# A change to a kernel

A Trainium2 kernel in raw Bass. Each change is traced through the code before it is run; then its result is given, and at the end why.

## The inputs

The reference program's inputs, by name, type and shape:

~~~text
x: float32 [50000, 128]
src: int32 [25000]
dst: int32 [25000]
edge_attr_128: float32 [25000, 128]
edge_type_1001: int32 [25000]
edge_weight: float32 [25000]
L0_gnn_W_self: float32 [2, 128, 128]
L0_gnn_b_self: float32 [2, 128]
L0_gnn_W_neigh: float32 [2, 128, 128]
L0_gnn_b_neigh: float32 [2, 128]
L0_gnn_layer_bias: float32 [2, 128]
L0_gnn_W_agg: float32 [128, 128]
L0_gnn_b_agg: float32 [128]
L1_gnn_W_lin: float32 [128, 128]
L1_gnn_b_lin: float32 [128]
L1_gnn_W_msg: float32 [128, 128]
L1_gnn_b_msg: float32 [128]
L1_gnn_W_upd: float32 [256, 128]
L1_gnn_b_upd: float32 [128]
L2_gnn_W1: float32 [256, 256]
L2_gnn_b1: float32 [256]
L2_gnn_ln_g: float32 [256]
L2_gnn_ln_b: float32 [256]
L2_gnn_W2: float32 [256, 128]
L2_gnn_b2: float32 [128]
L3_gnn_rel_emb: float32 [1001, 128]
L3_gnn_W1: float32 [128, 128]
L3_gnn_W2: float32 [128, 128]
L3_gnn_ln1_g: float32 [128]
L3_gnn_ln1_b: float32 [128]
L3_gnn_ln2_g: float32 [128]
L3_gnn_ln2_b: float32 [128]
~~~

## The kernel

This version passes the check below. Parts that the changes do not touch are left out, as marked.

~~~python
from contextlib import ExitStack
import concourse.bass as bass
from concourse import mybir
F32 = mybir.dt.float32
F16 = mybir.dt.float16
BF16 = mybir.dt.bfloat16
I32 = mybir.dt.int32
U16 = mybir.dt.uint16
ALU = mybir.AluOpType
ACT = mybir.ActivationFunctionType
AX_X = mybir.AxisListType.X
PE_ENGINE = mybir.EngineType.PE
ACT_ENGINE = mybir.EngineType.Activation
POOL_ENGINE = mybir.EngineType.Pool
P = 128
# ... lines 16 to 20 left out
K = 4
# ... lines 22 to 25 left out
TILES = -(-E // P)
FULL_PARTS = E // TILES
REST = E - FULL_PARTS * TILES
BATCHES = TILES // K
# ... lines 30 to 34 left out
RING = 16
# ... lines 36 to 38 left out
NEED = 104 - RING
EVAC = 4
ROW_RING = 8
FIELDS = 8
RECORD = {"dst": FIELDS + D, "src": FIELDS}
# ... lines 44 to 48 left out
def pipeline(engine, n, unroll, stages, tail=1):
# ... lines 50 to 55 left out
    def step(j, u):
        for item in stages:
            if item is SETTLE:
                engine.drain()
# ... lines 60 to 68 left out
    with engine.Fori(first // body, end // body) as j:
# ... lines 70 to 75 left out
def program(nc, t, out):
    ctx = ExitStack()
    with ctx:
        def sb(name, shape, dt=F32):
            return ctx.enter_context(nc.sbuf_tensor(name, shape, dt))
        def sem(name):
            return ctx.enter_context(nc.semaphore(name))
# ... lines 83 to 85 left out
        sum_d = {n: dram(f"sums_{n}", (GROUPS * P, ROWS)) for n in ("l0a", "l0b", "l1", "l2", "l3a", "l3b")}
        rec_d = {n: dram(f"records_by_{n}", (P * TILES, width), I32) for n, width in RECORD.items()}
        inv_d = {n: dram(f"inverse_{n}", (GROUPS * 3, ROWS), BF16) for n in ("l0", "l1", "l3")}
# ... lines 89 to 130 left out
        record = sb("record", [P, TILES, FIELDS], I32)
        place = {"src": sb("place_src", [P, TILES], I32)}
        sorted_by = {"dst": sb("sorted_by_dst", [P, TILES, FIELDS], I32)}
        node_at = {n: sb(f"node_at_{n}", [P, STEPS]) for n in ("dst", "src")}
        link3 = sb("link3", [3 * K + 3, 8, P], BF16)
        step_tab = {n: sb(f"step_tab_{n}", [1, FOURS, 2 * K], I32) for n in ("dst", "src")}
        wait_tab = {n: sb(f"wait_tab_{n}", [1, FOURS, 2], I32) for n in ("dst", "src")}
        group_tab = {n: sb(f"group_tab_{n}", [1, 104], I32) for n in ("dst", "src")}
        ring_tab = {n: sb(f"ring_tab_{n}", [1, 56], I32) for n in ("dst", "src")}
        group_at = {"src": sb("group_at_src", [P, STEPS + 3])}
        pick0 = {"src": sb("pick0_src", [P, STEPS])}
        pick1 = {"src": sb("pick1_src", [TILES - P, STEPS])}
        early = -(-nc.sbuf_base // 64) * 64
        sorted_by["src"] = sb("sorted_by_src", [P, TILES, FIELDS], I32)
# ... lines 145 to 148 left out
        class Arena:
            def __init__(self, at):
                self.at = at
            def __call__(self, name, shape, dt=F32):
# ... lines 153 to 155 left out
                held = nc.alloc_sbuf_tensor_at(name, shape, dt, offset=self.at)
                self.at += -(-size // 64) * 64
                return held
        front = Arena(base)
        total_row = {n: front(f"total_row_{n}", [1, GROUPS]) for n in ("dst", "src")}
        total_col = {n: front(f"total_col_{n}", [GROUPS, 1]) for n in ("dst", "src")}
# ... lines 162 to 169 left out
        place["dst"] = front("place_dst", [P, TILES], I32)
        group_at["dst"] = front("group_at_dst", [P, STEPS + 3])
        pick0["dst"] = front("pick0_dst", [P, STEPS])
        pick1["dst"] = front("pick1_dst", [TILES - P, STEPS])
# ... lines 174 to 202 left out
        low_f = {n: front(f"low_{n}", [P, TILES]) for n in ("dst", "src")}
        member = front("member", [P, TILES, GROUPS], BF16)
        pause = front("pause", [P, 100])
        row = front("row", [P, ROW_RING, K, FIELDS + D], I32)
# ... lines 207 to 216 left out
        parts = {n: front(f"parts_{n}", [GROUPS, 3, ROWS], BF16) for n in ("l0", "l1", "l3")}
        class Window:
            def __init__(self, name, at, hits, evacs, pair):
                held = Arena(at)
                self.hits, self.evacs, self.pair = hits, evacs, pair
                self.hit = held(f"hit{name}", [P, hits, ROWS], BF16)
                self.got = [held(f"got{name}{n}", [P, RING, D]) for n in range(1 + pair)]
                self.rest = [held(f"rest{name}{n}", [P, RING, D]) for n in range(1 + pair)]
                self.tail = [held(f"tail{name}{n}", [P, RING, 2 * D], BF16) for n in range(1 + pair)]
                self.evac = [held(f"evac{name}{n}", [P, evacs, ROWS]) for n in range(1 + pair)]
                self.got_hi = [buf[:, :, :].bitcast(BF16) for buf in self.got]
                self.rest_hi = [buf[:, :, :].bitcast(BF16) for buf in self.rest]
                self.hit_at, self.evac_at, self.end = at, held.at - (1 + pair) * evacs * ROWS * 4, held.at
            def free_below(self, end):
                first, last = (base - self.hit_at) // (2 * ROWS), -(-(end - self.hit_at) // (2 * ROWS))
                return 1 + max(i for i in range(STEPS) if first <= i % self.hits < last)
# ... lines 233 to 279 left out
        s_relst = sem("s_relst")
# ... lines 281 to 294 left out
        s_parts = sem("s_parts")
        s_partst = sem("s_partst")
        s_scat = [sem(f"s_scat{b}") for b in range(4)]
        s_row = [sem(f"s_row{b}") for b in range(ROW_RING)]
        s_scattered = sem("s_scattered")
        s_sorted = sem("s_sorted")
        s_tab1 = sem("s_tab1")
        s_tab2 = sem("s_tab2")
# ... lines 303 to 308 stand in the diff
        pool_step = sem("pool_step")
        sp_step = sem("sp_step")
        class Count:
            def __init__(self, semaphore, base):
                self.sem, self.base = semaphore, base
            def __call__(self, n):
                return self.sem, self.base + n
        WINDOWS = {"l0a": ("dst", SRC, t["x"], "weight"), "l0b": ("dst", SRC, x1_d, "weight"),
                   "l1": ("src", DST, xa_d, "plain"),
                   "l3a": ("dst", SRC, xc_d, "rel"), "l3b": ("dst", SRC, x5_d, "rel")}
        BUFFERS = {name: paired if name == "l0a" else single for name in WINDOWS}
        def edge_totals(name):
            w = BUFFERS[name]
            rel_loads = 16 * (WINDOWS[name][3] == "rel")
            made = {"hit": STEPS, "msg": BATCHES, "zero": GROUPS, "step": STEPS, "out": GROUPS * (1 + w.pair), "free": BATCHES * w.pair,
                    "refl": BATCHES * (rel_loads > 0)}
            for b in range(4):
                made[f"got{b}"] = 64 * len(range(b, BATCHES, 4))
                made[f"rel{b}"] = rel_loads * len(range(b, BATCHES, 4))
                made[f"pair{b}"] = 16 * w.pair * len(range(b, BATCHES, 4))
            for b in range(w.evacs):
                made[f"st{b}"] = 16 * (1 + w.pair) * len(range(b, GROUPS, w.evacs))
# ... lines 331 to 357 left out
                    handles[key], reached[key] = sem(key), 0
                made[name] = Count(handles[key], reached[key])
                reached[key] += total
            return made
        edge_s = {name: counts("e", edge_totals(name)) for name in WINDOWS}
        node_s = {phase: counts("n", node_totals(phase)) for phase in PHASES}
        ENGINES = 5
# ... lines 365 to 371 stand in the diff
            if group is not None:
                engine.wait_ge(*s[f"st{group % w.evacs}"](16 * (1 + w.pair) * (group // w.evacs + 1)))
                return
            for slot in range(w.evacs):
                engine.wait_ge(*s[f"st{slot}"](16 * (1 + w.pair) * len(range(slot, GROUPS, w.evacs))))
        def groups_out(engine, phase, groups):
            engine.wait_ge(*edge_s[FEEDS[phase]]["out"]((1 + BUFFERS[FEEDS[phase]].pair) * groups))
        def stores_done(engine, phase):
            for slot in range(4):
                engine.wait_ge(*node_s[phase][f"st{slot}"](16 * len(range(slot, GROUPS, 4))))
# ... lines 382 to 403 left out
        SORTS = ("dst", "src")
# ... lines 405 to 408 left out
        def attr_parts(b):
            v, full, k = t["edge_attr_128"], FULL_PARTS * TILES, b * K
            held = row[:, b % ROW_RING, :, FIELDS:FIELDS + D].bitcast(F32)
            whole = v[0:full, :].rearrange("(p k) d -> p k d", k=TILES)
            parts = [(held[lo:hi, :, :], whole[lo:hi, k:k + K, :]) for lo, hi in ((0, P - 16), (P - 16, FULL_PARTS))]
            if k + K <= REST:
                parts.append((held[FULL_PARTS:FULL_PARTS + 1, :, :], v[full + k:full + k + K, :].rearrange("(a k) d -> a k d", a=1)))
# ... lines 416 to 424 stand in the diff
            def held(semaphore, value):
                sp.wait_ge(semaphore, value)
                sp.sem_inc(sp_step, 1)
            sp.wait_ge(s_cdve, 1)
            for part, ap in edge_parts("dst", dst_i):
                sp.dma_start(part, ap).then_inc(s_dst, 16)
            sp.wait_ge(s_cdve, 2)
            for tile, ap in small_loads:
                sp.dma_start(tile[tuple(slice(None) for _ in tile.shape)], ap).then_inc(s_win, 16)
            sp.wait_ge(s_bpart, 1)
            for i in range(3):
                sp.dma_start(bias3[i:i + 1, :], bparts[0:1, i, :]).then_inc(s_brow, 16)
            for i in range(3):
                for k in range(K):
                    sp.dma_start(bmsg_k[K * i + k:K * i + k + 1, k * D:(k + 1) * D], bparts[0:1, i, BMSG:BMSG + D]).then_inc(s_brow, 16)
                    sp.dma_start(bmsg_k[3 * K + i:3 * K + i + 1, k * D:(k + 1) * D], bparts[0:1, i, BUPD:BUPD + D]).then_inc(s_brow, 16)
            sp.wait_ge(s_relok, 1)
            sp.dma_start(rel_d.rearrange("(p r) d -> p r d", r=11), rel_in[:, :, :]).then_inc(s_relst, 16)
            def rows_by_group(name):
                return inv_d[name].rearrange("(g a) n -> g a n", a=3)
            for at, name in enumerate(("l0", "l3", "l1")):
                sp.wait_ge(s_parts, at + 1)
                sp.dma_start(rows_by_group(name), parts[name][:, :, :]).then_inc(s_partst, 16)
# ... lines 448 to 456 stand in the diff
                if WINDOWS[name][3] == "rel":
                    for b in range(BATCHES):
                        if b >= 4:
                            sp.wait_ge(*s["refl"](b - 3))
                        sp.dma_start(rel[:, b % 4, :, :], rel_edge_d[:, b * K:(b + 1) * K, :]).then_inc(s[f"rel{b % 4}"].sem, 16)
                if BUFFERS[name].pair:
                    attr = rec_d["dst"].rearrange("(p k) f -> p k f", p=P)
                    for b in range(BATCHES):
                        if b >= 4:
                            sp.wait_ge(*s["free"](b - 3))
                        at = b * K % RING
                        sp.dma_start(paired.got[1][:, at:at + K, :].bitcast(I32), attr[:, b * K:b * K + K, FIELDS:FIELDS + D])\
                          .then_inc(s[f"pair{b % 4}"].sem, 16)
                if name == "l0b":
                    reload(sp, "src")
            def nodes(phase, front, front_free, late, ready, dest, lag):
                s = node_s[phase]
                sp.wait_ge(*edge_s[FEEDS[phase]]["step"](BUFFERS[FEEDS[phase]].free_below(loaded_to)))
                def fetch_rows(buf, table):
                    def fetch(i, slot, semaphore):
                        p = LAST_NODES if table.shape[0] == N and isinstance(i, int) and i == GROUPS - 1 else P
                        sp.dma_start(buf[0:p, slot, :, :], table[bass.ds(i * ROWS, p * K), :].rearrange("(p k) d -> p k d", k=K))\
                          .then_inc(semaphore, 16)
                    return fetch
                def fetch_block(buf, table, count):
                    def fetch(i, slot, semaphore):
                        sp.dma_start(buf[0:count, slot, :], table[bass.ds(i * count, count), :]).then_inc(semaphore, 16)
# ... lines 484 to 486 left out
                def load(i, q, slot):
                    if later(i, 8):
                        for f in front_free:
                            held(*s[f](i - 7))
                    if isinstance(i, int) and i < 8:
                        sums_stored(sp, phase, i)
                    elif isinstance(i, int) and i == 8:
                        sums_stored(sp, phase)
                    for kind, buf, table in front:
                        KINDS[kind](buf, table)(i, slot, s[f"in{slot}"].sem)
                def late_load(kind, buf, table, name, free):
                    def stage(i, q, slot):
                        if later(i, 4):
                            held(*s[free](i - 3))
                        KINDS[kind](buf, table)(i, slot % 4, s[f"{name}{slot % 4}"].sem)
                    return stage
                def store(i, q, slot):
                    held(*s[ready](i + 1))
                    p = LAST_NODES if dest is out and isinstance(i, int) and i == GROUPS - 1 else P
                    sp.dma_start(dest[bass.ds(i * ROWS, p * K), :].rearrange("(p k) d -> p k d", k=K),
                                 xout[0:p, slot % 4, :, :]).then_inc(s[f"st{slot % 4}"].sem, 16)
# ... lines 508 to 526 stand in the diff
        def _(pool):
            def held(semaphore, value):
                pool.wait_ge(semaphore, value)
                pool.sem_inc(pool_step, 1)
            pool.memset(ident[:, :], 0.0)
            pool.memset(neg_half[:, :], -0.5)
            pool.memset(pos_half[:, :], 0.5)
            pool.memset(below_p[:, :], 0.0)
# ... lines 535 to 548 left out
            def scatter(name, rows):
                n = SORTS.index(name)
                for b in range(BATCHES):
                    if b >= 4:
                        held(s_scat[b % 4], base_of(n, b % 4) + 64 * (b // 4))
                    of = rows(b)
                    for k in range(b * K, b * K + K):
                        pool.indirect_dma_start(out=rec_d[name], out_offset=bass.IndirectOffsetOnAxis(ap=place[name][:, k:k + 1], axis=0),
                                                in_=of(k), in_offset=None)\
                            .then_inc(s_scat[b % 4], 16)
                for b in range(4):
                    held(s_scat[b], base_of(n + 1, b))
                pool.sem_inc(s_scattered, 1)
            def as_placed(b):
                if b % 7 == 0:
                    held(s_place, b // 7 + 1)
# ... lines 565 to 567 left out
                held(s_row[b % ROW_RING], rows_in(b))
                return lambda k: row[:, b % ROW_RING, k % K, :]
            def as_turned(b):
                if b == 0:
                    held(s_place, 14)
                held(*node_s["d0"]["tx"](2 * b + 1))
                return lambda k: record[:, k, :]
            def base_of(n, b):
                return n * 64 * len(range(b, BATCHES, 4))
            pool.wait_ge(s_rel_in, 16)
            pool.tensor_tensor(rel_sq[:, :, :], rel_in[:, :, :], rel_in[:, :, :], ALU.mult).then_inc(s_relsq, 1)
# ... lines 579 to 585 stand in the diff
                by, field, table, kind = WINDOWS[name]
                for b in range(BATCHES):
                    if b >= 4:
                        j = b - 4
                        if j % 4 == 0:
                            _, free = nc.values_load_multi_w_load_instructions(
                                ring_tab[by][0:1, j:j + 4], engines=[POOL_ENGINE], min_val=1, max_val=STEPS + 1,
                                skip_runtime_bounds_check_because=IN_RANGE)
# ... lines 594 to 599 stand in the diff
                            .then_inc(s[f"got{b % 4}"].sem, 16)
            def add_x(i, q, slot):
                s = node_s["d1"]
                held(*s["xT"](i + 1))
                held(*s[f"in{slot}"](48 * (q + 1)))
                pool.tensor_tensor(sums[:, slot, :], sums[:, slot, :], xT[:, slot % 4, :], ALU.add).then_inc(s["add"].sem, 1)
            def join(i, q, slot):
                s = node_s["d1"]
                held(*s["act"](i + 1))
                if later(i, 2):
                    held(*s["y"](i - 1))
                pool.tensor_tensor(x2T[:, slot % 2, :], above[:, slot % 2, :], below[:, slot % 2, :], ALU.subtract)\
                    .then_inc(s["x2"].sem, 1)
            def scale(phase, layer):
                s = node_s[phase]
                def stage(i, q, slot):
                    held(*s["unit"](i + 1))
# ... lines 617 to 619 left out
            def power(phase, n, ready, done):
                s = node_s[phase]
                def stage(i, q, slot):
                    held(*s[ready](i + 1))
# ... lines 624 to 626 left out
                    held(*s[f"root{n}"](i + 1))
# ... lines 628 to 630 left out
            def rel_rows(half):
                b = half // 2
                if half % 2 == 0 and b >= 4:
                    held(rel_put[b % 4], 16 * (b // 4))
                for k in range(2 * (half % 2), 2 * (half % 2) + 2):
                    pool.indirect_dma_start(out=rel_get[:, b % 4, k, :], out_offset=None, in_=rel_d,
                                            in_offset=bass.IndirectOffsetOnAxis(ap=sorted_by["dst"][:, b * K + k, TYPE:TYPE + 1], axis=0))\
                        .then_inc(rel_got[b % 4], 16)
            def rel_store(b):
                held(rel_got[b % 4], 64 * (b // 4 + 1))
                pool.dma_start(rel_edge_d[:, b * K:(b + 1) * K, :], rel_get[:, b % 4, :, :]).then_inc(rel_put[b % 4], 16)
            def d2():
# ... lines 643 to 649 left out
                        g = i - behind
                        if 0 <= g < GROUPS:
                            root(g, g // 8, g % 8)
                    if i % 2 and 4 <= i < GROUPS + 4:
                        rel_store(i // 2 - 2)
                for b in range(4):
                    held(rel_put[b], 16 * len(range(b, BATCHES, 4)))
# ... lines 657 to 671 stand in the diff
        def _(dve):
            dve.memset(dst_i[:, :], int(NO_NODE))
            dve.memset(src_i[:, :], int(NO_NODE))
            dve.memset(type_i[:, :], 0)
            dve.memset(weight[:, :], 0.0)
            dve.drain().then_inc(s_cdve, 1)
            dve.memset(bias3[:, :], 0.0)
# ... lines 679 to 688 left out
            def members(name, nodes):
# ... lines 690 to 695 left out
                for c in range(4):
                    k = slice(c * BATCHES, (c + 1) * BATCHES)
                    dve.tensor_tensor(member[:, k, :],
                                      iota_t[:, 0:GROUPS].rearrange("p (a b) -> p a b", a=1).to_broadcast([P, BATCHES, GROUPS]),
                                      bin_f[:, k].rearrange("p (k a) -> p k a", a=1).to_broadcast([P, BATCHES, GROUPS]), ALU.is_equal)\
# ... lines 701 to 717 left out
            def places(name):
# ... lines 719 to 726 left out
                dve.sem_inc(s_summed, 1)
# ... lines 728 to 730 left out
                for i in range(BATCHES):
                    j = i % CHUNKS
                    if i >= 2:
                        dve.wait_ge(s_moved, BATCHES * n + i - ((1, 3)[j] if j < 2 else 2) + 1)
# ... lines 735 to 766 left out
            def in_parts(name, plus, least):
# ... lines 768 to 777 left out
                dve.tensor_tensor(parts[name][:, 2, :], remain[:, :], parts[name][:, 1, :], ALU.subtract).then_inc(s_parts, 1)
                dve.drain()
            def step_tables(name):
# ... lines 781 to 793 left out
                dve.tensor_scalar(past_ring[:, 0:BATCHES], iota_t[0:GROUPS, K - 1:K - 1 + TILES:K], end_col[:, 0:1], None, ALU.is_ge)
# ... lines 795 to 799 left out
                dve.tensor_tensor(ring_tab[name][:, 0:BATCHES], ps[0:1, 7, STEPS + 3:STEPS + 3 + BATCHES], iota_t[0:1, K:K + TILES:K], ALU.add)
# ... lines 801 to 810 left out
                dve.tensor_scalar(wait_tab[name][:, :, 1], tab_i[:, 1, K - 1:STEPS + 3:K], 1, GROUPS, ALU.add, ALU.min)
                dve.drain()
                dve.tensor_scalar(wait_tab[name][:, :, 0], tab_i[:, 3, K - 1:STEPS + 3:K], 1, BATCHES, ALU.add, ALU.min)
                dve.tensor_copy(step_tab[name][:, :, 0:K], tab_i[:, 2, :].rearrange("a (q j) -> a q j", j=K))
                dve.tensor_scalar(tab_i[:, 0, :], tab_i[:, 1, :], BANKS - 1, None, ALU.bitwise_and)
                dve.drain()
                dve.tensor_copy(step_tab[name][:, :, K:2 * K], tab_i[:, 0, :].rearrange("a (q j) -> a q j", j=K))
                dve.drain()
            def keys_of_tiles(name):
                n = SORTS.index(name)
                dve.wait_ge(s_sorted, 16 * (n + 1))
                dve.tensor_copy(keys_s[:, :], sorted_by[name][:, :, (DKEY, SKEY)[n]].bitcast(F32)).then_inc(s_tab3, 1)
                dve.wait_ge(s_tab4, n + 1)
                dve.tensor_copy(keys_t0[:, :], ps[:, 6, 0:P])
                dve.tensor_copy(keys_t1[:, :], ps[0:TILES - P, 6, P:2 * P])
                dve.drain().then_inc(s_tab3, 1)
            def nodes_of_steps(name):
                n = SORTS.index(name)
                dve.wait_ge(s_tab5, n + 1)
                dve.scalar_tensor_tensor(out=node_at[name][:, :], in0=group_at[name][:, 0:STEPS], scalar=-float(ROWS), in1=ps[:, 7, 0:STEPS],
                                         op0=ALU.mult, op1=ALU.add)
                dve.drain()
            dve.wait_ge(s_dst, 32)
            members("dst", dst_i)
# ... lines 835 to 837 left out
            places("dst")
# ... lines 839 to 846 left out
            step_tables("dst")
# ... lines 848 to 875 left out
               .then_inc(s_relok, 1)
            lows("dst")
            in_parts("l0", 1.0, 1.0)
            in_parts("l3", 0.0, 1.0)
            members("src", src_i)
            places("src")
            step_tables("src")
# ... lines 883 to 891 stand in the diff
                by, field, table, kind = WINDOWS[name]
                w = BUFFERS[name]
                hit, got, HITS = w.hit, w.got[0], w.hits
                made = [0]
                def hits(upto):
                    for i in range(made[0], min(upto, STEPS)):
                        if i >= HITS:
                            dve.wait_ge(*s["step"](i - HITS + 1))
                        dve.tensor_scalar(hit[:, i % HITS, :], node_of[:, :], node_at[by][:, i:i + 1], None, ALU.is_equal)\
                           .then_inc(s["hit"].sem, 1)
                    made[0] = max(made[0], min(upto, STEPS))
                def four(buf, b):
# ... lines 904 to 911 stand in the diff
                                          sorted_by[by][:, b * K:b * K + K, WEIGHT:WEIGHT + 1].bitcast(F32).to_broadcast([P, K, D]), ALU.mult)
                        dve.drain()
                    if kind == "rel":
                        dve.wait_ge(*s[f"rel{b % 4}"](16 * (b // 4 + 1)))
                        for k in range(K):
                            dve.tensor_tensor_reduce(out=prod[:, k, :], in0=got[:, (b * K + k) % RING, :], in1=rel[:, b % 4, k, :], scale=-2.0,
                                                     scalar=0.0, op0=ALU.mult, op1=ALU.add, accum_out=dot4[:, b % 2, k:k + 1])
# ... lines 919 to 923 left out
                        last.then_inc(s["refl"].sem, 1)
                        dve.drain()
                    if w.pair:
                        dve.wait_ge(*s[f"pair{b % 4}"](16 * (b // 4 + 1)))
                    for n in range(1 + w.pair):
                        dve.tensor_tensor(four(w.rest[n], b), four(w.got[n], b), upper(w.got_hi[n], b), ALU.subtract)
                    dve.drain()
# ... lines 931 to 937 stand in the diff
            def row_stats(*items, behind=1):
                def rows(n, buf, given):
                    def stage(i, q, slot):
                        for there in given:
                            dve.wait_ge(*there(i + 1))
                        for k in range(K):
                            dve.bn_stats(stat[:, n, k, :], buf[:, slot % buf.shape[1], k, :])
# ... lines 945 to 991 left out
            def d1():
# ... lines 993 to 1000 left out
                nodes_of_steps("src")
# ... lines 1002 to 1038 left out
                    if not layer:
                        dve.tensor_tensor(a, a, b3[:, layer:layer + 1, :].to_broadcast([P, K, D]), ALU.add).then_inc(s["norm"].sem, 1)
                        return
                    dve.wait_ge(*s["shifted"](i + 1))
                    dve.tensor_tensor(a, a, rows_of(6 + slot % 2), ALU.add).then_inc(s["res2"].sem, 1)
                pipeline(dve, GROUPS, 8, [(average(s, 4, None, 2), 3), (add_beta, 9)] +
                         row_stats((5, 0, products_d3, s["var"], s["mm"]), *([(9, 2, aff, s["o2"])] if layer else []), behind=0))
# ... lines 1046 to 1060 stand in the diff
            act.wait_ge(s_cdve, 1)
            for name, tile in (("src", src_i), ("edge_type_1001", type_i), ("edge_weight", weight)):
                for part, ap in edge_parts(name, tile):
                    act.dma_start(part, ap).then_inc(s_eload, 16)
            act.dma_start(rel_in[:, :, :], t["L3_gnn_rel_emb"].rearrange("(p r) d -> p r d", r=11)).then_inc(s_rel_in, 16)
            for b in range(BATCHES):
                if b >= ROW_RING:
                    act.wait_ge(s_scat[b % 4], 64 * (b // 4 - 1))
                if b == 0:
                    act.wait_ge(s_record, 1)
                for part, ap in attr_parts(b):
                    act.dma_start(part, ap).then_inc(s_row[b % ROW_RING], 16)
# ... lines 1073 to 1080 stand in the diff
                by = WINDOWS[name][0]
                w = BUFFERS[name]
                halves = ((0, sum_d[name]), (1, sum_d["l2"]))[0:1 + w.pair]
                def clear(g):
                    for h, _ in halves:
# ... lines 1086 to 1091 stand in the diff
                    if g % 4 == 0:
                        _, done = nc.values_load_multi_w_load_instructions(
                            group_tab[by][0:1, g:g + 4], engines=[ACT_ENGINE], min_val=1, max_val=STEPS,
                            skip_runtime_bounds_check_because=IN_RANGE)
                    if g >= w.evacs:
                        act.wait_ge(*s[f"st{slot}"](16 * len(halves) * (g // w.evacs)))
                    act.wait_ge(s["step"].sem, done[g % 4] & 511)
                    for h, _ in halves:
                        act.activation(w.evac[h][:, slot, :], ps[:, BANKS * h + g % BANKS, :], ACT.Copy).then_inc(s["out"].sem, 1)
                    act.wait_ge(*s["out"](len(halves) * (g + 1)))
                    if g + BANKS < GROUPS:
                        clear(g)
                    for h, dest in halves:
                        act.dma_start(dest[g * P:(g + 1) * P, :], w.evac[h][:, slot, :]).then_inc(s[f"st{slot}"].sem, 16)
# ... lines 1106 to 1165 left out
                def relu(i, q, slot):
                    act.wait_ge(*s["norm"](i + 1))
                    if later(i, 4):
                        act.wait_ge(*s[f"st{slot % 4}"](16 * (2 * q + slot // 4)))
                    act.activation(xout[:, slot % 4, :, :], aff[:, slot, :, :], ACT.Relu).then_inc(s["act"].sem, 1)
                pipeline(act, GROUPS, 8, [(norm("d3b", xout, "norm", None, aff, 2, "rstd2"), 11) if layer else (relu, 10),
                                          (norm(phase, aff, "unit", "norm" if layer else "act", products_d3), 7)])
# ... lines 1173 to 1187 stand in the diff
            def four_members(name, chunk):
                return member[:, bass.ds(chunk * K, K), :].rearrange("p k b -> p (k b)")
            def over_four(ap):
                return ap.rearrange("p (a b) -> p a b", a=1).to_broadcast([ap.shape[0], K, GROUPS])
            def moved(name):
                n = SORTS.index(name)
                for i in range(BATCHES):
                    pe.wait_ge(s_member, 4 * n + K * i // BATCHES + 1)
                    if (K * i + K - 1) // BATCHES > K * i // BATCHES:
                        pe.wait_ge(s_member, 4 * n + (K * i + K - 1) // BATCHES + 1)
                    h = i % CHUNKS % 2
                    last = pe.matmul(ps[:, 2 + h, 0:K * GROUPS], ident_bf[:, :], four_members(name, i), start=(i < 2),
                                     stop=(i >= BATCHES - 2), skip_group_check=True)
# ... lines 1201 to 1216 left out
                for i in range(BATCHES):
                    pe.wait_ge(s_spot, BATCHES * n + i + 1)
# ... lines 1219 to 1226 left out
            def counted(name):
                n = SORTS.index(name)
                if n:
                    pe.wait_ge(s_parts, 2)
# ... lines 1231 to 1240 left out
                pe.sem_inc(s_counted, 1)
            def keys_of_tiles(name):
                n = SORTS.index(name)
                pe.wait_ge(s_tab3, 2 * n + 1)
                pe.transpose(ps[:, 6, 0:P], keys_s[:, 0:P], ident[:, :])
                pe.transpose(ps[0:TILES - P, 6, P:2 * P], keys_s[:, P:TILES], ident[:, :]).then_inc(s_tab4, 1)
            def nodes_of_steps(name):
                n = SORTS.index(name)
                pe.wait_ge(s_tab3, 2 * n + 2)
                pe.matmul(ps[:, 7, 0:STEPS], keys_t0[:, :], pick0[name][:, :], start=True, stop=False)
                pe.matmul(ps[:, 7, 0:STEPS], keys_t1[:, :], pick1[name][:, :], start=False, stop=True).then_inc(s_tab5, 1)
            pe.wait_ge(s_cdve, 3)
            moved("dst")
            step_tables("dst")
            pe.wait_ge(s_win, 16 * len(small_loads))
            pe.matmul(ps[:, 0, 0:D], w_linT[:, :], w_upd[:, 0, :], start=True, stop=True, skip_group_check=True)
            pe.matmul(ps[:, 0, D:2 * D], w_msgT[:, :], w_upd[:, 1, :], start=True, stop=True, skip_group_check=True)
            pe.matmul(ps[0:1, 0, 2 * D:3 * D], b_lin[:, :], w_upd[:, 0, :], start=True, stop=True, skip_group_check=True)
            pe.matmul(ps[0:1, 0, 3 * D:4 * D], b_msg[:, :], w_upd[:, 1, :], start=True, stop=True, skip_group_check=True).then_inc(s_comb, 1)
            counted("dst")
            moved("src")
            step_tables("src")
            counted("src")
# ... lines 1264 to 1270 stand in the diff
                by = WINDOWS[name][0]
                def numbers(table, q, lo, hi):
                    return nc.values_load_multi_w_load_instructions(
                        table[by][0:1, q, lo:hi], engines=[PE_ENGINE], min_val=0, max_val=TILES,
                        skip_runtime_bounds_check_because=IN_RANGE)[1]
                def waits_of(q):
                    return nc.values_load_multi_w_load_instructions(
                        wait_tab[by][0:1, q:q + 2, :].rearrange("a q f -> a (q f)"), engines=[PE_ENGINE], min_val=0, max_val=TILES,
                        skip_runtime_bounds_check_because=IN_RANGE)[1]
                w = BUFFERS[name]
                def products(i, slot, bank):
                    slot = nc.s_assert_within(slot, 0, RING - 1, skip_runtime_bounds_check_because=IN_RANGE)
                    bank = nc.s_assert_within(bank, 0, BANKS - 1, skip_runtime_bounds_check_because=IN_RANGE)
                    for h in range(1 + w.pair):
                        into = ps[:, BANKS * h:BANKS * h + BANKS, :][:, bass.ds(bank, 1), :].rearrange("p a n -> p (a n)")
                        for part in (w.got_hi[h][:, bass.ds(slot, 1), 1:2 * D:2], w.rest_hi[h][:, bass.ds(slot, 1), 1:2 * D:2],
                                     w.tail[h][:, bass.ds(slot, 1), 0:D]):
                            last = pe.matmul(into, part.rearrange("p a d -> p (a d)"), w.hit[:, i % w.hits, :], start=False, stop=False,
                                             skip_group_check=True)
                    last.then_inc(s["step"].sem, 1)
                waits = waits_of(0)
                of = numbers(step_tab, 0, 0, 2 * K)
                for q in range(FOURS):
                    ready, clear = waits[2 * (q % 2):2 * (q % 2) + 2]
                    pe.wait_ge(*s["hit"](min(K * q + K, STEPS)))
                    pe.wait_ge(s["msg"].sem, ready & 63)
                    pe.wait_ge(s["zero"].sem, clear & 127)
                    for j in range(min(K, STEPS - K * q)):
                        products(K * q + j, of[j], of[K + j])
                    if q + 1 < FOURS:
                        of = numbers(step_tab, q + 1, 0, 2 * K)
                        if q % 2:
                            waits = waits_of(q + 1)
                if name == "l0b":
                    keys_of_tiles("src")
# ... lines 1306 to 1327 left out
            def bias(bank, lo, n, width):
                pe.matmul(ps[:, bank, 0:ROWS], ones_bf[:, :],
                          bias3[:, lo:lo + width].rearrange("p (a d) -> p a d", a=1).to_broadcast([P, n, width]),
# ... lines 1331 to 1347 left out
            def d1():
# ... lines 1349 to 1369 left out
                nodes_of_steps("src")
# ... lines 1371 to 1457 left out
                    if later(i, 2):
                        pe.wait_ge(*s["res2"](i - 1))
                    b = 6 + slot % 2
                    bias(b, BLN, K, D)
                    pe.matmul(ps[:, b, :], ident[:, :], xres[:, slot % 4, :, :].rearrange("p k d -> p (k d)"), start=False, stop=True,
                              skip_group_check=True).then_inc(s["shifted"].sem, 1)
                pipeline(pe, GROUPS, 8, ([(shifted, 8)] if layer else []) + [(products, 4), (spread(s, 4, 2), 2)])
# ... lines 1465 to 1479 stand in the diff
    import numpy as _np
    import concourse.bacc as _bacc
    from concourse import mybir as _mybir
    from concourse.bass_utils import run_bass_kernel_spmd as _run
    nc = _bacc.Bacc("TRN2", target_bir_lowering=False, num_devices=1)
    arrays, tensors = {}, {}
    for name, value in inputs.items():
# ... lines 1487 to 1496 left out
~~~

## The check

Each version is built for the chip and then run in the instruction-level simulator with its race detector on. The run must end, and the outputs must be finite and agree with the reference within bounds. A version can fail by a data race, a semaphore race, a deadlock, NaN or inf, wrong values, a read of memory that it has not written, or a refusal by the build. The simulator fills memory that was never written with NaN and refuses most reads of bytes that still belong to an earlier tile.

## Change 1, to the kernel above

~~~diff
--- before.py
+++ after.py
@@ -303,6 +303,8 @@
         s_tab3 = sem("s_tab3")
         s_tab4 = sem("s_tab4")
         s_tab5 = sem("s_tab5")
+        s_nodes = sem("s_nodes")
+        s_front = sem("s_front")
         s_stage = sem("s_stage")
         rel_got = [sem(f"rel_got{b}") for b in range(4)]
         rel_put = [sem(f"rel_put{b}") for b in range(4)]
@@ -365,7 +367,8 @@
         def stage_end(engine):
             engine.drain().then_inc(s_stage, 1)
         def stage_begin(engine, n):
-            engine.wait_ge(s_stage, ENGINES * n)
+            if n:
+                engine.wait_ge(s_stage, ENGINES * n)
         FEEDS = {"d0": "l0a", "d1": "l0b", "d2": "l1", "d3a": "l3a", "d3b": "l3b"}
         def sums_stored(engine, phase, group=None):
             w, s = BUFFERS[FEEDS[phase]], edge_s[FEEDS[phase]]
@@ -416,9 +419,16 @@
             return parts
         def rows_in(b):
             return 16 * sum(3 + (i * K + K <= REST) for i in range(b % ROW_RING, b + 1, ROW_RING))
+        RELOADS = {"dst": ((0, 16), (16, TILES)), "src": ((0, TILES),)}
+        def setup_done(engine):
+            engine.wait_ge(s_parts, 4)
+            engine.wait_ge(s_partst, 96)
+            engine.wait_ge(s_relst, 16)
         def reload(engine, name):
             engine.wait_ge(s_scattered, SORTS.index(name) + 1)
-            engine.dma_start(sorted_by[name][:, :, :], rec_d[name].rearrange("(p k) f -> p k f", p=P)[:, :, 0:FIELDS]).then_inc(s_sorted, 16)
+            whole = rec_d[name].rearrange("(p k) f -> p k f", p=P)
+            for lo, hi in RELOADS[name]:
+                engine.dma_start(sorted_by[name][:, lo:hi, :], whole[:, lo:hi, 0:FIELDS]).then_inc(s_sorted if hi == TILES else s_front, 16)
         block = ctx.enter_context(nc.Block())
         @block.sync
         def _(sp):
@@ -448,9 +458,8 @@
             sp.wait_ge(s_parts, 4)
             for i in range(3):
                 sp.dma_start(linked_d.rearrange("(g a k) p -> g a (k p)", a=3, k=K)[:, i, :], linked[:, :]).then_inc(s_partst, 16)
-            sp.wait_ge(s_partst, 96)
-            sp.wait_ge(s_relst, 16)
-            stage_end(sp)
+            setup_done(sp)
+            sp.wait_ge(s_scattered, 1)
             def edges(name, n):
                 stage_begin(sp, n)
                 s = edge_s[name]
@@ -508,19 +517,19 @@
                 pipeline(sp, GROUPS, 8, [(load, 0)] + [(late_load(*item[:-1]), item[-1]) for item in late] + [(store, lag)])
                 stores_done(sp, phase)
                 stage_end(sp)
-            edges("l0a", 1)
+            edges("l0a", 0)
             nodes("d0", [("rows", xin, t["x"]), ("sums", sums, sum_d["l0a"]), ("inv", inv3, inv_d["l0"])], ["tx", "nT"], [],
                   "act", x1_d, 9)
-            edges("l0b", 2)
+            edges("l0b", 1)
             nodes("d1", [("rows", xin, x1_d), ("sums", sums, sum_d["l0b"]), ("inv", inv3, inv_d["l0"])], ["tx", "nT"],
                   [("rows", xres, t["x"], "ra", "res", 7)], "norm", xa_d, 14)
-            edges("l1", 3)
+            edges("l1", 2)
             nodes("d2", [("rows", xin, xa_d), ("sums", sums, sum_d["l1"]), ("inv", inv3, inv_d["l1"]), ("link", link3, linked_d)],
                   ["res", "nT", "mm"], [("sums", sums2, sum_d["l2"], "ra", "hm", 2)], "norm", xc_d, 13)
-            edges("l3a", 4)
+            edges("l3a", 3)
             nodes("d3a", [("sums", sums, sum_d["l3a"]), ("inv", inv3, inv_d["l3"])], ["nT"], [("rows", xin, xc_d, "ra", "mm", 1)],
                   "act", x5_d, 12)
-            edges("l3b", 5)
+            edges("l3b", 4)
             nodes("d3b", [("sums", sums, sum_d["l3b"]), ("inv", inv3, inv_d["l3"])], ["nT"],
                   [("rows", xin, x5_d, "ra", "mm", 1), ("rows", xres, xc_d, "rb", "shifted", 5)], "norm", out, 13)
         @block.gpsimd
@@ -579,7 +588,8 @@
             pool.wait_ge(s_relss, 1)
             pool.tensor_tensor(rel_nm[:, :], rel_ss[:, :], pos_half[0:91, :], ALU.pow).then_inc(s_relnm, 1)
             scatter("dst", as_placed)
-            stage_end(pool)
+            setup_done(pool)
+            held(s_front, 16)
             def edges(name, n):
                 stage_begin(pool, n)
                 s = edge_s[name]
@@ -594,6 +604,8 @@
                         held(s["step"].sem, free[j % 4] & 511)
                         if BUFFERS[name].pair:
                             pool.sem_inc(s["free"].sem, 1)
+                    if name == "l0a" and b == RELOADS["dst"][0][1] // K:
+                        held(s_sorted, 16)
                     for k in range(b * K, b * K + K):
                         pool.indirect_dma_start(out=BUFFERS[name].got[0][:, k % RING, :], out_offset=None, in_=table,
                                                 in_offset=bass.IndirectOffsetOnAxis(ap=sorted_by[by][:, k, field:field + 1], axis=0))\
@@ -657,15 +669,15 @@
             def beside(work):
                 work()
                 stage_end(pool)
-            edges("l0a", 1)
+            edges("l0a", 0)
             beside(lambda: scatter("src", as_turned))
-            edges("l0b", 2)
+            edges("l0b", 1)
             beside(lambda: pipeline(pool, GROUPS, 8, [(add_x, 4), (join, 8), (power("d1", 0, "var", "rstd"), 12)]))
-            edges("l1", 3)
+            edges("l1", 2)
             beside(d2)
-            edges("l3a", 4)
+            edges("l3a", 3)
             beside(lambda: pipeline(pool, GROUPS, 8, [(scale("d3a", 0), 8), (power("d3a", 0, "var", "rstd"), 6)]))
-            edges("l3b", 5)
+            edges("l3b", 4)
             beside(lambda: pipeline(pool, GROUPS, 8, [(scale("d3b", 1), 8), (power("d3b", 0, "var", "rstd"), 6),
                                                       (power("d3b", 2, "o2", "rstd2"), 10)]))
         @block.vector
@@ -883,9 +895,6 @@
             lows("src")
             in_parts("l1", 0.0, 1.0)
             dve.tensor_scalar(linked[:, :], ps[0:GROUPS, 1, :], 1.0, None, ALU.min).then_inc(s_parts, 1)
-            keys_of_tiles("dst")
-            nodes_of_steps("dst")
-            stage_end(dve)
             def edges(name, n):
                 stage_begin(dve, n)
                 s = edge_s[name]
@@ -904,8 +913,7 @@
                     return buf[:, (b * K) % RING:(b * K) % RING + K, :]
                 def upper(buf, b):
                     return buf[:, (b * K) % RING:(b * K) % RING + K, 1:2 * D:2]
-                hits(32)
-                for b in range(BATCHES):
+                def message(b):
                     dve.wait_ge(*s[f"got{b % 4}"](64 * (b // 4 + 1)))
                     if kind == "weight":
                         dve.tensor_tensor(four(got, b), four(got, b),
@@ -931,7 +939,22 @@
                     for n in range(1 + w.pair):
                         last = dve.tensor_tensor(four(w.tail[n], b)[:, :, 0:D], four(w.rest[n], b), upper(w.rest_hi[n], b), ALU.subtract)
                     last.then_inc(s["msg"].sem, 1)
-                    hits(min(32 + 18 * (b + 1), b * K + K + NEED))
+                def ahead_of(b):
+                    if w.pair:
+                        return min(8 + 32 * b, b * K + K + NEED)
+                    return min(32 + 18 * (b + 1), b * K + K + NEED)
+                if w.pair:
+                    dve.wait_ge(s_front, 16)
+                    message(0)
+                    keys_of_tiles("dst")
+                    nodes_of_steps("dst")
+                    dve.sem_inc(s_nodes, 1)
+                    hits(ahead_of(0))
+                else:
+                    hits(32)
+                for b in range(w.pair, BATCHES):
+                    message(b)
+                    hits(ahead_of(b))
                 hits(STEPS)
                 if name == "l0b":
                     keys_of_tiles("src")
@@ -1046,15 +1069,15 @@
             def nodes(phase):
                 phase()
                 stage_end(dve)
-            edges("l0a", 1)
+            edges("l0a", 0)
             nodes(d0)
-            edges("l0b", 2)
+            edges("l0b", 1)
             nodes(d1)
-            edges("l1", 3)
+            edges("l1", 2)
             nodes(d2)
-            edges("l3a", 4)
+            edges("l3a", 3)
             nodes(lambda: d3("d3a", 0))
-            edges("l3b", 5)
+            edges("l3b", 4)
             nodes(lambda: d3("d3b", 1))
         @block.scalar
         def _(act):
@@ -1073,8 +1096,7 @@
                 act.dma_start(row[:, b % ROW_RING, :, 0:FIELDS], record[:, b * K:b * K + K, :]).then_inc(s_row[b % ROW_RING], 16)
             act.wait_ge(s_cdve, 3)
             reload(act, "dst")
-            act.wait_ge(s_sorted, 16)
-            stage_end(act)
+            setup_done(act)
             def edges(name, n):
                 stage_begin(act, n)
                 s = edge_s[name]
@@ -1086,6 +1108,8 @@
                         last = act.activation(ps[:, BANKS * h + g % BANKS, :], zeros[:, :], ACT.Copy)
                     last.then_inc(s["zero"].sem, 1)
                 for b in range(BANKS):
+                    if w.pair and b == 2:
+                        act.wait_ge(s_nodes, 1)
                     clear(b)
                 for g in range(GROUPS):
                     slot = g % w.evacs
@@ -1173,15 +1197,15 @@
             def nodes(phase):
                 phase()
                 stage_end(act)
-            edges("l0a", 1)
+            edges("l0a", 0)
             nodes(d0)
-            edges("l0b", 2)
+            edges("l0b", 1)
             nodes(d1)
-            edges("l1", 3)
+            edges("l1", 2)
             nodes(d2)
-            edges("l3a", 4)
+            edges("l3a", 3)
             nodes(lambda: d3("d3a", 0))
-            edges("l3b", 5)
+            edges("l3b", 4)
             nodes(lambda: d3("d3b", 1))
         @block.tensor
         def _(pe):
@@ -1264,7 +1288,6 @@
             keys_of_tiles("dst")
             nodes_of_steps("dst")
             pe.wait_ge(s_brow, 16 * (3 + 6 * K))
-            stage_end(pe)
             def edges(name, n):
                 stage_begin(pe, n)
                 s = edge_s[name]
@@ -1465,15 +1488,15 @@
             def nodes(phase):
                 phase()
                 stage_end(pe)
-            edges("l0a", 1)
+            edges("l0a", 0)
             nodes(d0)
-            edges("l0b", 2)
+            edges("l0b", 1)
             nodes(d1)
-            edges("l1", 3)
+            edges("l1", 2)
             nodes(d2)
-            edges("l3a", 4)
+            edges("l3a", 3)
             nodes(lambda: d3("d3a", 0))
-            edges("l3b", 5)
+            edges("l3b", 4)
             nodes(lambda: d3("d3b", 1))
 _TURNED = ("L0_gnn_W_self", "L0_gnn_W_neigh", "L0_gnn_W_agg", "L1_gnn_W_lin", "L1_gnn_W_msg", "L3_gnn_W1", "L3_gnn_W2")
 def kernel(**inputs):
~~~

### Trace

1. Hunks in order.
   - Two semaphores, `s_nodes` and `s_front`, are added.
   - `stage_begin` skips its wait when n is 0.
   - `RELOADS` cuts the dst reload into tiles 0..15 (`s_front`) and 16..TILES (`s_sorted`). `setup_done` waits on `s_parts`, `s_partst` and `s_relst`.
   - SP, Pool and Activation replace the setup `stage_end` by `setup_done`. SP adds `s_scattered` 1, and Pool adds `s_front` 16 and, in l0a at b = 4, `s_sorted` 16.
   - DVE and PE lose the setup `stage_end`. DVE moves `keys_of_tiles("dst")` and `nodes_of_steps("dst")` behind `message(0)`, then increments `s_nodes`.
   - The pace of `hits` changes for the paired window.
   - Activation holds `clear(2)` behind `s_nodes`.
   - All stage numbers drop by one.

2. Stage arithmetic. Each of five engines formerly incremented `s_stage` once at setup and once after each node phase. Setup's increment is gone, so after d0 the total is 5, and `edges("l0b", 1)` waits for 5. After d1 it is 10 against `edges("l1", 2)`, and after d3a 20 against `edges("l3b", 4)`. All five engines use the same numbers. Consistent.

3. Can `setup_done` be met? `s_parts` receives one from each of three `in_parts` calls and one from `linked`, which makes 4. `s_partst` gets three stores of `parts` and three of `linked`: 6 × 16 = 96. `s_relst` gets 16. None of these depends on the moved key work: DVE raises `s_parts` to 4 before entering l0a, and SP issues the stores before its own wait. Neither count rises afterwards, so no later increment can stand in.

4. Does the new order deadlock?
   - DVE: `s_front` 16, then `got0` 64 and `pair0` 16.
   - `s_front` comes from Activation's reload, which needs `s_scattered` 1, and that comes from Pool's dst scatter before `setup_done`.
   - `got0` needs Pool past `setup_done` and `s_front`; `pair0` needs SP past `s_scattered` 1. Batches 0 to 3 wait for no step.
   - PE sits at `s_tab3` 1 until DVE finishes `message(0)`, and nothing in `message(0)` needs PE.
   - Pool at b = 4 waits first on `step`, then on `s_sorted`. Steps need the keys, which need `s_sorted`, which is Activation's already issued DMA.

   The chain has no cycle.

5. Split reload. Batches 0..3 read tiles 0..15, exactly `lo:hi` of the first DMA. Batch 4 reads tile 16, and `RELOADS["dst"][0][1] // K` is 16 // 4 = 4, before its first gather. DVE's `message(0)` reads weights of tiles 0..3 after `s_front`; `message(1)` onward follows `keys_of_tiles`, which waits for `s_sorted` 16. Each semaphore has one dst DMA of 16, so a full count means landed data, as the Trainium skill's DMA page requires. The src reload brings `s_sorted` to 32 in l0b, behind the stage wait that DVE and Pool have both reached.

6. Hit pacing. Old limit: min(32 + 18(b+1), 4b + 92). New: min(8 + 32b, 4b + 92).
   - b = 0: old 50, new 8.
   - b = 1: old 68, new 40.
   - b = 2: old 86, new 72.
   - b = 3: both 104.
   - b = 4: both 108, and all later trips are equal.

   Before `message(4)`, the first that needs a freed got slot, DVE has made the same 104 hits as before. The earlier smaller limits ask for no more `step` counts, so HITS blocks no sooner. PE's first block needs 4 hits and gets 8. No starvation arises. The loop starts at `w.pair` = 1 for l0a and at 0 for the others, so `msg` still totals BATCHES.

7. PSUM. BANKS is 4, since h = 1 addresses the upper half of eight banks. `clear(0)` writes banks 0 and 4, `clear(1)` banks 1 and 5, `clear(2)` banks 2 and 6, `clear(3)` banks 3 and 7. The keys use bank 6 and the nodes bank 7. Could Activation zero them too early? It waits for `s_nodes` before b = 2. DVE increments that after the drain of `nodes_of_steps`, which itself waited for `s_tab5` from PE. Banks 0, 1, 4 and 5: DVE's last setup read there is `linked` from bank 1, whose completion makes `s_parts` 4, and Activation waits for 4. PE's remaining setup writes are only to banks 6 and 7. The PSUM page forbids two engines in one bank and quadrant at once; these are different banks.

8. Written bits. The dst key matmuls open with `start=True` on bank 7 and precede all edge products on PE. Products use `start=False` onto zeros, so add and overwrite agree, as the PSUM page states.

9. Tables. `ring_tab`, `group_tab`, `step_tab` and `wait_tab` were ordered by the barrier. Pool and Activation now read after `s_parts` 4, raised by DVE after both `step_tables` calls and their drains. PE reads `step_tab` after its waits on `s_tab3`, raised later still on DVE. Closed for all three readers.

10. Shared SBUF: the front arena against the paired window.
    - Who overwrites early? Pool writes `got[0]`, SP writes `got[1]`, DVE writes `rest` and `tail`, Activation writes `evac`.
    - `row` and `place_dst` are read by the scatter; `scatter` holds every `s_scat` before `s_scattered`. SP waits for that, and Pool issued it.
    - `parts` and `linked` are read by SP's DMAs, and `s_partst` 96 covers them for Pool, SP and Activation. DVE inherits it through `got0`.
    - `member` and other DVE or PE scratch: `s_parts` 4 follows the last such use.

11. What about tiles the moved work still reads: `group_at_dst`, `pick0_dst`, `pick1_dst`, `keys_s` and `keys_t*`? The first three lie near the start of `front`, and a window begins with `hit`, many KiB deep (1 KiB per hit, for ROWS = 512). Hits come only after `nodes_of_steps` drained, and PE's reads end at `s_tab5`. Only an overlap with `got`, `rest` or `tail` would hurt. Window positions and the key tiles' allocation are left out, so no printed line shows such an overlap.

12. Does PE or DVE lose an order on constants? PE keeps `s_brow`, then waits on `hit`, `msg` and `zero`; these carry DVE, Pool and Activation. DVE gets Pool and SP through `got0` and `pair0`. Pool's src scatter reuses `s_scat` only after d0's `tx`, past Activation's dst waits. `s_scattered` reaches 2 only after SP's d0 loads, past SP's wait for 1.

13. Weighing. No printed fault remains. The riskiest new access is Activation's clearing of banks 6 and 7 beside the moved key work, closed by `act.wait_ge(s_nodes, 1)`. The unprinted remainder is the placement of the key tiles under the window, where a data race would be the likely form. The forecast is a pass.

Verdict before the run: it passes the check (chance of passing: 77 in 100).

### Result

The version passed the check. It also gave the right result on a Trainium2 chip.

## Why change 1 passed

A near version failed with a semaphore race:

~~~text
SemaphoreRace: Pool (I-6683) waits for semaphore $144 s_sorted >= 16, which can be met by Activation (I-27954) (incremented it to 16) and also by Activation (I-27955) (incremented it to 32): on hardware the wait may pass after either.
~~~

From that version to this one:

~~~diff
--- before.py
+++ after.py
@@ -305,4 +305,5 @@
         s_tab5 = sem("s_tab5")
         s_nodes = sem("s_nodes")
+        s_front = sem("s_front")
         s_stage = sem("s_stage")
         rel_got = [sem(f"rel_got{b}") for b in range(4)]
@@ -428,5 +429,5 @@
             whole = rec_d[name].rearrange("(p k) f -> p k f", p=P)
             for lo, hi in RELOADS[name]:
-                engine.dma_start(sorted_by[name][:, lo:hi, :], whole[:, lo:hi, 0:FIELDS]).then_inc(s_sorted, 16)
+                engine.dma_start(sorted_by[name][:, lo:hi, :], whole[:, lo:hi, 0:FIELDS]).then_inc(s_sorted if hi == TILES else s_front, 16)
         block = ctx.enter_context(nc.Block())
         @block.sync
@@ -589,5 +590,5 @@
             scatter("dst", as_placed)
             setup_done(pool)
-            held(s_sorted, 16)
+            held(s_front, 16)
             def edges(name, n):
                 stage_begin(pool, n)
@@ -605,5 +606,5 @@
                             pool.sem_inc(s["free"].sem, 1)
                     if name == "l0a" and b == RELOADS["dst"][0][1] // K:
-                        held(s_sorted, 32)
+                        held(s_sorted, 16)
                     for k in range(b * K, b * K + K):
                         pool.indirect_dma_start(out=BUFFERS[name].got[0][:, k % RING, :], out_offset=None, in_=table,
@@ -830,5 +831,5 @@
             def keys_of_tiles(name):
                 n = SORTS.index(name)
-                dve.wait_ge(s_sorted, (32, 48)[n])
+                dve.wait_ge(s_sorted, 16 * (n + 1))
                 dve.tensor_copy(keys_s[:, :], sorted_by[name][:, :, (DKEY, SKEY)[n]].bitcast(F32)).then_inc(s_tab3, 1)
                 dve.wait_ge(s_tab4, n + 1)
@@ -944,4 +945,5 @@
                     return min(32 + 18 * (b + 1), b * K + K + NEED)
                 if w.pair:
+                    dve.wait_ge(s_front, 16)
                     message(0)
                     keys_of_tiles("dst")
~~~

The change splits the dst reload into two DMAs that are in flight together. Pool and DVE may begin on tiles 0 to 15 while the rest still travels. That is safe only because each DMA has its own count: `.then_inc(s_sorted if hi == TILES else s_front, 16)`. `held(s_front, 16)` can then be met by the front DMA alone, and `held(s_sorted, 16)` at b = 4 by the rest alone.

In the near version both DMAs raised `s_sorted`. Its message says that Pool's wait for `s_sorted >= 16` can be met by Activation (I-27954) or (I-27955); in the differing lines the only Pool wait for 16 there is the old `held(s_sorted, 16)` before l0a. Passing it on the second DMA's increments would let Pool gather with offsets from tiles that had not landed.

The deciding rule is in the message, and the Trainium skill's DMA page agrees: two DMAs in flight on one semaphore can fill a count of 16 with mixed engine completions, so a wait for one of them alone needs a semaphore that the other does not raise. DVE's l0a path gained `dve.wait_ge(s_front, 16)` before `message(0)`, which reads weights of tiles 0 to 3. The src reload still shares `s_sorted`, but it is issued in l0b, after `keys_of_tiles("dst")` and Pool have passed 16.

The trace in hindsight. The forecast was right. Step 5 decided it: one dst DMA per semaphore, 16 each. Step 7 stands: after `linked`, which reads bank 1 and makes `s_parts` 4, no later setup read of banks 0, 1, 4 or 5 is printed. Step 10 is loose: "`member` and other DVE or PE scratch: `s_parts` 4 follows the last such use" rests on left-out lines, as the key scratch is used later, which step 11 takes up. Step 11 rests on left-out window positions, and step 7 takes the value of BANKS from the upper-half indexing. Step 6 recounts correctly: 8, 40, 72, 104, 108. The pass settles step 11's doubt about an overlap for the simulated run.

To carry over. When one DMA is split into two so that a consumer may start on the first part, check that each part raises its own semaphore, or that the second part's increments are ordered after the first's or after the wait for the first, and that every reader waits for the count that covers its tiles.
